# A change to a kernel

A Trainium2 kernel in raw Bass. Each change is traced through the code before it is run; then its result is given, and at the end why.

## The inputs

From the reference program:

~~~python
kernel_name = 'mk_macaron_d1_jaxref_r8_1f7a91'
~~~

The reference program's inputs, by name, type and shape:

~~~text
L0_attn_x: float32 [1, 2048, 128]
L0_attn_in_proj_w: float32 [128, 288]
L0_attn_conv_w: float32 [4, 1, 288]
L0_attn_conv_b: float32 [288]
L0_attn_theta: float32 [1, 1, 32, 4, 4]
L0_attn_decay_slopes: float32 [28]
L0_attn_anchor_slopes: float32 [4]
L0_attn_score_scale: float32 [32]
L0_attn_deriv_logits: float32 [3]
L0_attn_norm_scale: float32 [32]
L0_attn_W_re: float32 [16, 4]
L0_attn_W_im: float32 [16, 4]
L0_attn_out_proj_w: float32 [128, 128]
L0_ffn_gate_w: float32 [8, 128]
L0_ffn_gate_b: float32 [8]
L0_ffn_w1: float32 [8, 512, 128]
L0_ffn_b1: float32 [8, 512]
L0_ffn_w2: float32 [8, 128, 512]
L0_ffn_b2: float32 [8, 128]
~~~

## The kernel

This version passes the check below. Parts that the changes do not touch are left out, as marked.

~~~python
from contextlib import ExitStack
import numpy as np
import concourse.bass as bass
from concourse import mybir
F32 = mybir.dt.float32
BF16 = mybir.dt.bfloat16
I32 = mybir.dt.int32
ALU = mybir.AluOpType
ACT = mybir.ActivationFunctionType
AX = mybir.AxisListType
P = 128
L = 2048
D = 128
NT = L // P
GT = 4
NG = NT // GT
CH = GT * P
E = 8
HID = 512
# ... lines 20 to 25 stand in the diff
ACT_M = (M, M, M, M)
A = 4
CK = 4
PAD = CK - 1
# ... lines 30 to 32 left out
ROUND = 12582912.0
ROUND_POS = 8388608.0
TWO_PI = float(np.nextafter(np.float32(2 * np.pi), np.float32(0)))
# ... lines 36 to 39 left out
        self.engine, self.semaphore, self.count = engine, semaphore, 0
    def did(self, instruction):
        self.count += 1
        instruction.then_inc(self.semaphore, 1)
    def wait(self):
        self.engine.wait_ge(self.semaphore, self.count)
    def then(self, instruction):
        self.did(instruction)
        self.wait()
def build(nc, x, gate_w, gate_b, w1, b1, w2, b2, in_w, conv_w, conv_b, theta, score_par, deriv,
          norm_scale, w_reim, out_w, out):
    with ExitStack() as ctx:
        def sb(name, shape, dt=F32):
            return ctx.enter_context(nc.sbuf_tensor(name, shape, dt))
        def pb(name, shape=(P, 512), dt=F32):
            return ctx.enter_context(nc.psum_tensor(name, list(shape), dt))
        def sem(name):
            return ctx.enter_context(nc.semaphore(name))
# ... lines 58 to 73 stand in the diff
        ns_sb = sb("ns_sb", [P, 2, M])
        wri_sb = sb("wri_sb", [P, 2, M, H])
# ... lines 76 to 81 left out
        ones_b = sb("ones_b", [P, P], BF16)
        rev_e = sb("rev_e", [P, E])
        ones_n = sb("ones_n", [P, P])
        pass_no = sb("pass_no", [P, NPASS])
# ... lines 86 to 88 left out
        half_pi = sb("half_pi", [P, 1])
# ... lines 90 to 96 left out
        rows = sb("rows", [P, NT, 2, D])
# ... lines 98 to 107 left out
        tok_i = sb("tok_i", [P, NT], I32)
# ... lines 109 to 118 stand in the diff
        pw = sx
        val = sb("val", [P, 2, CH])
        gate = sb("gate", [P, NG, CH])
        in_blk = val[:, :, :].rearrange("p i n -> p (i n)").bitcast(BF16)[:, 0:NT * 3 * NT].rearrange(
            "p (n i b) -> p n i b", i=3, b=NT)
        ub = sb("ub", [P, M, CH])
        vb = sb("vb", [P, M, CH])
# ... lines 126 to 143 stand in the diff
        p_t = pb("p_t")
        p_m = pb("p_m")
        p_a = pb("p_a")
        p_b = pb("p_b")
        p_c = pb("p_c")
# ... lines 149 to 155 stand in the diff
        p_hd = (p_y, p_x)
        unread = p_t
        p_turned = lambda q: (p_t, p_d, p_c, p_b)[q % NG] if q < 2 * NG or q == 3 * NG - 1 else p_t
        LOG = p_a[:, 0:P].rearrange("p (n e) -> p n e", e=E)
# ... lines 160 to 162 left out
        SUMS = p_m[:, 3 * P:4 * P]
# ... lines 164 to 167 left out
        s_w1 = sem("s_w1")
        s_w2 = sem("s_w2")
        s_b = sem("s_b")
# ... lines 171 to 180 left out
        th_ready = sem("th_ready")
# ... lines 182 to 185 left out
        rstd_ready = sem("rstd_ready")
# ... lines 187 to 191 left out
        lg_done = sem("lg_done")
# ... lines 193 to 198 stand in the diff
        tok_ready = sem("tok_ready")
# ... lines 200 to 202 left out
        h_done = sem("h_done")
        w1_ready = sem("w1_ready")
        hT_ready = sem("hT_ready")
        y_done = sem("y_done")
        xb_ready = sem("xb_ready")
# ... lines 208 to 215 left out
        zv_done = sem("zv_done")
        zg_done = sem("zg_done")
        pwp_done = sem("pwp_done")
        val_ready = sem("val_ready")
        gate_ready = sem("gate_ready")
        ua_ready = sem("ua_ready")
        v_ready = sem("v_ready")
# ... lines 223 to 225 left out
        r_ready = sem("r_ready")
        abs_ready = sem("abs_ready")
        sin_ready = sem("sin_ready")
        cos_ready = sem("cos_ready")
        g_ready = sem("g_ready")
        im_ready = sem("im_ready")
        re_ready = sem("re_ready")
        re_sums = sem("re_sums")
        im_sums = sem("im_sums")
        sums_ready = sem("sums_ready")
# ... lines 236 to 238 left out
        sq_ready = sem("sq_ready")
# ... lines 240 to 245 stand in the diff
        rsp_done = sem("rsp_done")
        yg_ready = sem("yg_ready")
        yt_ready = sem("yt_ready")
        o_done = sem("o_done")
# ... lines 250 to 255 stand in the diff
                by_v = sum(V_TILES) * f + sum(V_TILES[:g])
                engine.wait_ge(xn_ready, by_v + min(n + 1, V_TILES[g]))
                if n >= V_TILES[g]:
                    engine.wait_ge(xna_ready, GT * q - by_v + n + 1 - V_TILES[g])
            elif g == NG - 1:
                engine.wait_ge(xn_ready, 2 * sum(V_TILES) + n + 1)
# ... lines 262 to 265 left out
        def _(sp):
# ... lines 267 to 273 left out
            for dst, src in ((inw_sb[:, :], in_w),
# ... lines 275 to 277 left out
                             (th_sb[:, :], theta), (sp_sb[:, :], score_par),
                             (dl_sb[:, :], deriv.broadcast_to([P, 3])),
# ... lines 280 to 288 stand in the diff
                    if f == 0:
                        sp.wait_ge(s_x[g], 16)
                        xn_waits(sp, g, GT - 1)
                    else:
                        sp.wait_ge(x_ready, g + 1)
                        xn_waits(sp, 2 * NG + g, GT - 1)
# ... lines 295 to 304 left out
        def _(pool):
# ... lines 306 to 321 left out
            steps.did(g_.memset(xT[:, 0:PAD], 0.0))
# ... lines 323 to 329 stand in the diff
            steps.did(g_.iota(tile_no[:, :], pattern=[[1, NT]], base=0, channel_multiplier=0, allow_small_or_imprecise_dtypes=True))
            g_.iota(head_i[:, :], pattern=[[0, 1]], base=0, channel_multiplier=1).then_inc(const_ready, 1)
# ... lines 332 to 349 left out
            for c in range(NG):
                e = expand[K * c:K * (c + 1), :]
                steps.then(g_.affine_select(out=e, in_=e, compare_op=ALU.is_ge, fill=0.0, base=0, pattern=[[1, P]], channel_multiplier=-H))
# ... lines 353 to 358 stand in the diff
                pool.wait_ge(slot_ready, f + 1)
                col = lambda ap: ap.rearrange("p (n a) -> p n a", a=1).broadcast_to([P, NT, NT])
                g_.tensor_tensor(in_blk[:, :, 0, :], in_blk[:, :, 2, :], col(tile_no[:, :]), ALU.mult).then_inc(in_blk_ready, 1)
            def passes(f):
                dst = (x1_rows, out)[f]
# ... lines 364 to 378 left out
            def polynomial(c):
                x_c = val[:, c % 2, :]
                pool.wait_ge(val_ready, c + 1)
                if c == 0:
                    pool.wait_ge(dmix_ready, 1)
                if c >= 2:
                    pool.wait_ge(g_ready, c - 1)
# ... lines 386 to 406 stand in the diff
        @block.scalar
        def _(act):
            def normalise(f):
                act.wait_ge(rstd_ready, f + 1)
# ... lines 411 to 413 left out
                for g in range(NG):
                    for n in range(GT * g + V_TILES[g], GT * (g + 1)):
                        nc.scalar.activation(xn[:, n, :], xr[:, n, :], ACT.Identity, scale=ln[:, 6, n:n + 1],
                                             bias=ln[:, 3, n:n + 1]).then_inc(xna_ready, 1)
            def expand_rs(c):
                act.wait_ge(root_ready, c + 1)
                if c >= 1:
                    act.wait_ge(rsp_done, c)
# ... lines 422 to 434 stand in the diff
                                         bias=ln[:, 3, n:n + 1]).then_inc(xna_ready, 1)
            def to_free(q):
                g = q % NG
                act.wait_ge(xt_done, q + 1)
                nc.scalar.copy(xT[:, PAD + CH * g:PAD + CH * (g + 1)], p_turned(q)[:, :]).then_inc(xT_ready, 1)
# ... lines 440 to 443 left out
            def roots(f):
                act.wait_ge(var_ready, f + 1)
                nc.scalar.activation(ln[:, 6, :], ln[:, 7, :], ACT.Sqrt).then_inc(sd_ready, 1)
            def time_weights():
                act.wait_ge(pre_dve, 1)
                nc.scalar.activation(ln1[:, 1:2], ln1[:, 0:1], ACT.Exp, scale=-1.0).then_inc(pre_act, 1)
                act.wait_ge(pre_dve, 2)
                nc.scalar.activation(dl_sb[:, :], dl_sb[:, :], ACT.Exp).then_inc(pre_act, 1)
                act.wait_ge(pre_dve, 3)
                nc.scalar.activation(tw[:, :], pos[:, :], ACT.Exp, scale=ln1[:, 0:1]).then_inc(pre_act, 1)
            act.wait_ge(ones_ready, 1)
            nc.scalar.activation(spare[:, :], ones_b[:, 0:1], ACT.Sqrt)
            roots(0)
            normalise(0)
            to_free(0)
            to_free(1)
            act.wait_ge(lgT_done, 1)
            nc.scalar.copy(sx[:, :], p_x[:, :]).then_inc(lgT_ready, 1)
            tokens_in_block(0)
            def passes(f):
                p0, x0 = NPASS * f, NT * f
# ... lines 465 to 488 stand in the diff
                    act.wait_ge(poly_ready, c - 1)
                    act.wait_ge(ua_ready, sum(ACT_M[:c - 1]))
                nc.scalar.activation(val[:, c % 2, :], p_a[:, :], ACT.Identity, bias=cbv_sb[:, 0:1]).then_inc(val_ready, 1)
            def score_copy():
                act.wait_ge(s_done, 1)
                nc.scalar.copy(zs[:, 0:PAD], p_y[:, 0:PAD]).then_inc(zs_ready, 1)
                nc.scalar.copy(zs[:, PAD:PAD + CH], p_x[:, :]).then_inc(zs_ready, 1)
            def score_exp():
                act.wait_ge(sx_ready, 1)
                nc.scalar.activation(sx[:, :], sx[:, :], ACT.Exp).then_inc(ex_ready, 1)
            def gates(c):
                act.wait_ge(zg_done, c + 1)
# ... lines 501 to 526 stand in the diff
            def real_squares(c):
                if c >= 1:
                    act.wait_ge(parts_done, c)
                act.wait_ge(re_sums, M * (c + 1))
                nc.scalar.activation(sq[:, 0:M, :], num[:, 0:M, :], ACT.Square).then_inc(sq_ready, 1)
            def imag_squares(c):
                act.wait_ge(im_sums, M * (c + 1))
                nc.scalar.activation(sq[:, M:2 * M, :], num[:, M:2 * M, :], ACT.Square).then_inc(sq_ready, 1)
            def folded_squares(c):
                act.wait_ge(parts_done, c + 1)
                if c >= 1:
                    act.wait_ge(sq_done, c)
                nc.scalar.copy(parts[:, :], p_m[:, :]).then_inc(parts_ready, 1)
            passes(0)
            time_weights()
            nc.scalar.activation(spare[:, :], ones_b[:, 0:1], ACT.Sqrt)
            roots(1)
            normalise(1)
# ... lines 545 to 587 stand in the diff
            passes(1)
        @block.tensor
        def _(pe):
            mm = nc.tensor.matmul
            def keep_warm(n):
                ones = ones_b[:, :].rearrange("p (a n) -> p a n", a=1).broadcast_to([P, GT, P])
                for _ in range(n):
                    mm(p_b[:, :], ones_b[:, :], ones, start=True, stop=True)
            def turn(q):
                if 2 * NG < q < 3 * NG - 1:
                    pe.wait_ge(xT_ready, q - NG)
                for n in range(GT):
                    xn_waits(pe, q, n)
                    last = nc.tensor.transpose(p_turned(q)[:, P * n:P * (n + 1)], xn[:, GT * (q % NG) + n, :], ident[:, :])
                last.then_inc(xt_done, 1)
# ... lines 603 to 636 left out
            def slot_tokens(f):
                pe.wait_ge(in_blk_ready, 2 * (f + 1))
                for n in range(NT):
                    if n % (NT // 2) == 0:
                        pe.wait_ge(in_slot_ready, 2 * f + n // (NT // 2) + 1)
                    last = mm(p_c[:, 0:2 * NT], in_slot[:, :, n], in_blk[:, n, 0:2, :].rearrange("p i b -> p (i b)"),
                              start=(n == 0), stop=(n == NT - 1))
                last.then_inc(inv_done, 1)
            def passes(f):
                p0, x0 = NPASS * f, NT * f
# ... lines 647 to 661 stand in the diff
                    pe.wait_ge(hT_ready, p0 + i + 1)
                    if p0 + i >= 2:
                        pe.wait_ge(yb_ready, p0 + i - 1)
                    for j in range(HC):
                        last = mm(p_ys[i % 2][:, 0:P], hT[:, i % 2, P * j:P * (j + 1)],
                                  w2_sb[:, bass.ds(e, 1), j, :].rearrange("p a d -> p (a d)"),
# ... lines 668 to 692 stand in the diff
                    last = mm(p_a[:, :], cw_sb[:, j, 0:D], xT[:, CH * c + j:CH * c + j + CH], start=(j == 0), stop=(j == CK - 1))
                last.then_inc(zv_done, 1)
            def project_gates(c):
                if c >= 1:
                    pe.wait_ge(gate_ready, c)
                for j in range(CK):
                    last = mm(p_b[:, :], cw_sb[:, j, D:2 * D], xT[:, CH * c + j:CH * c + j + CH], start=(j == 0), stop=(j == CK - 1))
                last.then_inc(zg_done, 1)
            def spread(dst, src):
                return nc.tensor.transpose(dst, src.rearrange("p k h -> p (k h)"), ident[:, :])
            def weights(c):
                pe.wait_ge(pw_ready, 1)
                if c >= 1:
                    pe.wait_ge(g_ready, c)
                rows_c = slice(K * c, K * (c + 1))
                mm(p_c[:, :], expand[rows_c, :], pw[rows_c, :], start=True, stop=True).then_inc(pwp_done, 1)
# ... lines 709 to 726 left out
            def square_sums(c):
                pe.wait_ge(parts_ready, c + 1)
                for n in range(GT):
                    last = mm(SUMS[:, K * n:K * (n + 1)], parts[:, P * n:P * (n + 1)], fold[:, :], start=True, stop=True)
                last.then_inc(sq_done, 1)
# ... lines 732 to 739 left out
            def head(c, i):
                if i < M:
                    pe.wait_ge(re_sums, M * c + i + 1)
                else:
                    pe.wait_ge(im_sums, M * c + i - M + 1)
                return mm(p_hd[c % 2][:, :], wbd_sb[:, i, :, :].rearrange("p k h -> p (k h)"), num[:, i, :],
                          start=(i == 0), stop=(i == 2 * M - 1))
            def real_heads(c):
                if c >= 2:
                    pe.wait_ge(yt_ready, c - 1)
# ... lines 750 to 760 stand in the diff
                pe.wait_ge(yt_ready, c + 1)
                if c >= 1:
                    pe.wait_ge(x_ready, c)
                for n in range(GT):
                    last = mm(p_d[:, P * n:P * (n + 1)], ygt_of(c)[:, P * n:P * (n + 1)], ow_sb[:, :], start=True, stop=True)
# ... lines 766 to 770 left out
            for q in range(NG):
# ... lines 772 to 834 stand in the diff
        @block.vector
        def _(dve):
            steps, roots = Steps(dve, dve_step), Steps(dve, root_ready)
            v = nc.vector
            ts, tt, stt = v.tensor_scalar, v.tensor_tensor, v.scalar_tensor_tensor
            def over(ap, n):
                return ap.rearrange("p (a m) -> p a m", a=1).broadcast_to([ap.shape[0], n, ap.shape[1]])
# ... lines 842 to 880 left out
            def route(f):
# ... lines 882 to 912 left out
                steps.then(tt(past[:, :, :], each(pass_no[:, :], CUTS), over(cut8[:, 2, :], NPASS), ALU.is_ge))
                steps.then(v.tensor_reduce(pass_f[:, 0, :], past[:, :, :], AX.X, ALU.add))
# ... lines 915 to 922 stand in the diff
                steps.then(tt(past[:, :, :], each(pass_f[:, 2, :], CUTS), over(cuts, NPASS), ALU.is_ge))
                steps.then(v.tensor_reduce(pass_f[:, 3, :], past[:, :, :], AX.X, ALU.add))
                steps.then(tt(maskh[:, :], pass_f[:, 3, :], pass_f[:, 0, :], ALU.is_equal))
                steps.then(ts(maskh[:, :], maskh[:, :], 0.5, None, ALU.mult))
# ... lines 927 to 951 stand in the diff
                    dve.wait_ge(xb_ready, p0 + min(i + 2, NPASS))
                    if i == NPASS - 1:
                        dve.wait_ge(yb_ready, p0 + i)
# ... lines 955 to 970 stand in the diff
                dve.wait_ge(const_ready, 1)
                ts(ln1[:, 0:1].bitcast(I32), slope.bitcast(I32), 0x7FFFFFFF, None, ALU.bitwise_and).then_inc(pre_dve, 1)
                steps.then(v.tensor_reduce(dmix[:, 0:1], dl_sb[:, :], AX.X, ALU.max))
                ts(dl_sb[:, :], dl_sb[:, :], dmix[:, 0:1], None, ALU.subtract).then_inc(pre_dve, 1)
# ... lines 975 to 1003 left out
            def score_weights():
# ... lines 1005 to 1010 left out
                ts(sx[:, :], sx[:, :], 20.0, None, ALU.min).then_inc(sx_ready, 1)
            def time_weights():
                dve.wait_ge(ex_ready, 1)
# ... lines 1014 to 1021 stand in the diff
                if c >= 1:
# ... lines 1023 to 1051 stand in the diff
                tt(xr[:, t, :], xr[:, t, :], p_d[:, :].rearrange("p (n d) -> p n d", d=D), ALU.add).then_inc(x_ready, 1)
            def group_stats(c):
                dve.wait_ge(x_ready, c + 1)
                row_stats(GT * c, GT)
            def invert_sums(c):
# ... lines 1057 to 1063 stand in the diff
                v.reciprocal(ln[:, 7, at], ln[:, 5, at]).then_inc(var_ready, 1)
            def shifts(i, n0, nt):
                at = slice(n0, n0 + nt)
                dve.wait_ge(sd_ready, 2 + i + 1)
# ... lines 1068 to 1074 stand in the diff
            def gate_heads(c):
                dve.wait_ge(w_done, c + 1)
                dve.wait_ge(gate_ready, c + 1)
# ... lines 1078 to 1084 left out
            def to_free(q):
                g = q % NG
                dve.wait_ge(xt_done, q + 1)
                v.tensor_copy(xT[:, PAD + CH * g:PAD + CH * (g + 1)], p_turned(q)[:, :]).then_inc(xTv_ready, 1)
# ... lines 1089 to 1097 left out
            norm(1)
# ... lines 1099 to 1131 stand in the diff
            norm_last()
# ... lines 1133 to 1169 left out
~~~

## The check

Each version is built for the chip and then run in the instruction-level simulator with its race detector on. The run must end, and the outputs must be finite and agree with the reference within bounds. A version can fail by a data race, a semaphore race, a deadlock, NaN or inf, wrong values, a read of memory that it has not written, or a refusal by the build. The simulator fills memory that was never written with NaN and refuses most reads of bytes that still belong to an earlier tile.

## Change 1, to the kernel above

~~~diff
--- before.py
+++ after.py
@@ -20,6 +20,8 @@
 HC = HID // P
 CUTS = E - 1
 NPASS = NT + CUTS
+FEW = 8
+WID = HID + HC + D
 K = 32
 H = D // K
 M = 4
@@ -58,16 +60,16 @@
         pairs = nc.dram_tensor("pairs", (L, 2 * D), F32, kind="Internal").ap()
         x1_rows = nc.dram_tensor("x1_rows", (L, D), F32, kind="Internal").ap()
         pairs_v = pairs.rearrange("(n p) (i d) -> p n i d", p=P, i=2)
-        w1_sb = sb("w1_sb", [P, E, HID])
+        w1_sb = sb("w1_sb", [P, E, WID])
         w2_sb = sb("w2_sb", [P, E, HC, D])
         b1_sb = sb("b1_sb", [P, E, HC])
-        b2_sb = sb("b2_sb", [P, E, D])
         gw_sb = sb("gw_sb", [P, K])
         gb_sb = sb("gb_sb", [P, E])
         inw_sb = sb("inw_sb", [P, TOTAL])
         cw_sb = sb("cw_sb", [P, CK, 2 * D])
         cbv_sb = sb("cbv_sb", [P, 2])
         th_sb = sb("th_sb", [P, M])
+        thb_sb = sb("thb_sb", [P, M])
         sp_sb = sb("sp_sb", [P, CK + 3])
         dl_sb = sb("dl_sb", [P, 3])
         dmix = sb("dmix", [P, 8])
@@ -109,10 +111,10 @@
         past = sb("past", [P, NPASS, CUTS])
         pass_f = sb("pass_f", [P, 4, NPASS])
         maskh = sb("maskh", [P, NPASS])
-        exp_i = sb("exp_i", [P, NPASS], I32)
-        blk_i = sb("blk_i", [P, NPASS], I32)
+        exp_i = sb("exp_i", [P, NPASS + 1], I32)
+        blk_i = sb("blk_i", [P, NPASS + 1], I32)
         xT = sb("xT", [P, PAD + L])
-        w1_now = sb("w1_now", [P, 2, HID])
+        w1_now = sb("w1_now", [P, 3, WID])
         hT = sb("hT", [P, 2, HID])
         zs = sb("zs", [P, PAD + CH])
         sx = sb("sx", [P, CH])
@@ -126,18 +128,17 @@
         sn = rows[:, NT // 2:NT, :, :].rearrange("p n i d -> p (n i d)").rearrange("p (m t) -> p m t", m=M)
         cs = sb("cs", [P, M, CH])
         ga = sb("ga", [P, 2, CH])
-        g_sb = w1_now[:, 1, :]
+        g_sb = w1_now[:, 2, 0:CH]
         den = sb("den", [P, CH])
         pos = den
         earlier = sb("earlier", [P, P])
         imb = sb("imb", [P, M, CH])
         xsT = imb[:, :, :].rearrange("p m (g t) -> p (m g) t", t=P)
         num = sb("num", [P, 2 * M, CH])
-        carry = sb("carry", [P, 2 * M, 1])
+        spare = sb("spare", [P, 1])
         sq = sb("sq", [P, 2 * M, CH])
         sums_inv = sb("sums_inv", [P, P])
         parts = sb("parts", [P, CH])
-        spare = sb("spare", [P, 1])
         rs = rows[:, 0:2, :, :].rearrange("p r i (k h) -> p (r i) k h", h=H)
         ln1 = sb("ln1", [P, 5])
         slope = sp_sb[:, CK + 2:CK + 3]
@@ -149,7 +150,7 @@
         p_d = pb("p_d")
         p_y = pb("p_y")
         p_x = pb("p_x")
-        in_slot = w1_now[:, :, :].rearrange("p i n -> p (i n)").bitcast(BF16).rearrange("p (s n) -> p s n", n=NT)
+        in_slot = w1_now[:, :, :].rearrange("p i n -> p (i n)")[:, 0:P * NT // 2].bitcast(BF16).rearrange("p (s n) -> p s n", n=NT)
         INV = p_c[:, 0:2 * NT].rearrange("p (i b) -> p i b", b=NT)
         p_h = (p_a, p_b)
         p_xs, p_ys = (p_x, p_t), (p_y, p_m)
@@ -193,6 +194,7 @@
         oh_ready = sem("oh_ready")
         rank_done = sem("rank_done")
         slot_ready = sem("slot_ready")
+        b1_ready = sem("b1_ready")
         in_blk_ready = sem("in_blk_ready")
         in_slot_ready = sem("in_slot_ready")
         inv_done = sem("inv_done")
@@ -240,6 +242,7 @@
         var_ready = sem("var_ready")
         sd_ready = sem("sd_ready")
         w_done = sem("w_done")
+        w_real = sem("w_real")
         sq_done = sem("sq_done")
         root_ready = sem("root_ready")
         rs_ready = sem("rs_ready")
@@ -250,6 +253,11 @@
         dve_step = sem("dve_step")
         pool_step = sem("pool_step")
         N_SMALL = 10 * 16
+        def numbers(engine, table, i, top):
+            _, values = nc.values_load_multi_w_load_instructions(
+                table[0:1, i:min(i + FEW, NPASS)], engines=(engine,), min_val=0, max_val=top,
+                skip_runtime_bounds_check_because="the pass tables are counts of comparisons, between 0 and their limit by construction")
+            return list(values)
         def xn_waits(engine, q, n):
             f, g = divmod(q, NG)
             if f < 2:
@@ -280,9 +288,9 @@
                              (ns_sb[:, :, :], norm_scale), (wri_sb[:, :, :, :], w_reim),
                              (ow_sb[:, :], out_w)):
                 sp.dma_start(dst, src).then_inc(s_small, 16)
-            sp.dma_start(w1_sb[:, :, :], w1).then_inc(s_w1, 16)
+            sp.dma_start(w1_sb[:, :, 0:HID], w1).then_inc(s_w1, 16)
             sp.dma_start(b1_sb[:, :, :], b1).then_inc(s_b, 16)
-            sp.dma_start(b2_sb[:, :, :].rearrange("p e d -> p (e d)"), b2.broadcast_to([P, E * D])).then_inc(s_b, 16)
+            sp.dma_start(w1_sb[:, :, HID + HC:WID], b2.rearrange("a (e d) -> a e d", e=E).broadcast_to([P, E, D])).then_inc(s_b, 16)
             def store_pairs(f):
                 for g in range(NG):
                     t = slice(GT * g, GT * (g + 1))
@@ -323,7 +331,6 @@
             steps.did(g_.memset(ones_n[:, :], 1.0))
             steps.did(g_.memset(half_pi[:, :], float(np.pi / 2)))
             steps.did(g_.memset(round_c[:, :], ROUND))
-            steps.did(g_.memset(carry[:, :, :], 0.0))
             steps.did(g_.iota(rev_e[:, :], pattern=[[-1, E]], base=E, channel_multiplier=0, allow_small_or_imprecise_dtypes=True))
             steps.did(g_.iota(pass_no[:, :], pattern=[[1, NPASS]], base=0, channel_multiplier=0, allow_small_or_imprecise_dtypes=True))
             steps.did(g_.iota(tok_no[:, :], pattern=[[0, 1]], base=0, channel_multiplier=1, allow_small_or_imprecise_dtypes=True))
@@ -353,6 +360,8 @@
                 steps.then(g_.affine_select(out=e, in_=e, compare_op=ALU.is_ge, fill=0.0, base=H - 1, pattern=[[-1, P]], channel_multiplier=H))
             pool.wait_ge(s_small, N_SMALL)
             g_.tensor_scalar(th_sb[:, :], th_sb[:, :], float(1 / (2 * np.pi)), 0.0, ALU.mult, ALU.add).then_inc(th_ready, 1)
+            pool.wait_ge(th_ready, 1)
+            g_.tensor_scalar(thb_sb[:, :], th_sb[:, :], cbv_sb[:, 0:1], 0.0, ALU.mult, ALU.add).then_inc(th_ready, 1)
             g_.tensor_tensor(wri_sb[:, :, :, :], wri_sb[:, :, :, :],
                              ns_sb[:, :, :].rearrange("p r (m a) -> p r m a", a=1).broadcast_to([P, 2, M, H]), ALU.mult).then_inc(wri_ready, 1)
             def token_blocks(f):
@@ -386,21 +395,41 @@
                 ga_c = ga[:, c % 2, :]
                 steps.then(g_.tensor_scalar(ga_c, x_c, dmix[:, 6:7], dmix[:, 4:5], ALU.mult, ALU.add))
                 g_.tensor_tensor(ga_c, ga_c, x_c, ALU.mult).then_inc(poly_ready, 1)
+            def phases(c):
+                pool.wait_ge(val_ready, c + 1)
+                pool.wait_ge(r_ready, M + c - 1)
+                for m in range(M):
+                    g_.tensor_scalar(ub[:, m, :], val[:, c % 2, :], th_sb[:, m:m + 1], 0.0, ALU.mult, ALU.add).then_inc(ua_ready, 1)
+            def times_envelope(dst, src):
+                return g_.tensor_tensor(dst[:, :, :], src[:, :, :],
+                                        g_sb.rearrange("p (a m) -> p a m", a=1).broadcast_to([P, M, CH]), ALU.mult)
+            def real(c):
+                pool.wait_ge(cos_ready, c + 2)
+                pool.wait_ge(g_ready, c + 1)
+                times_envelope(cs, cs).then_inc(re_ready, 1)
             def imag(c):
                 pool.wait_ge(sin_ready, c + 1)
-                pool.wait_ge(re_ready, c + 1)
-                if c >= 1:
+                if c == 0:
+                    pool.wait_ge(re_ready, 2)
+                else:
                     pool.wait_ge(im_sums, M * c)
-                g_.tensor_tensor(imb[:, :, :], sn[:, :, :], g_sb.rearrange("p (a m) -> p a m", a=1).broadcast_to([P, M, CH]),
-                                 ALU.mult).then_inc(im_ready, 1)
+                times_envelope(imb, sn).then_inc(im_ready, 1)
             token_blocks(0)
+            pool.wait_ge(s_b, 32)
+            g_.tensor_copy(w1_sb[:, :, HID:HID + HC], b1_sb[:, :, :]).then_inc(b1_ready, 1)
             passes(0)
             polynomial(0)
+            imag(0)
             polynomial(1)
-            for c in range(NG):
+            for c in range(1, NG):
+                if c + 1 < NG:
+                    phases(c + 1)
+                if c >= 2:
+                    polynomial(c)
+                real(c)
+                if c == 1:
+                    polynomial(2)
                 imag(c)
-                if c + 2 < NG:
-                    polynomial(c + 2)
             token_blocks(1)
             passes(1)
             pool.wait_ge(s_scat, 16 * 2 * NT)
@@ -422,13 +451,15 @@
                 nc.scalar.activation(rs[:, :, :, :].rearrange("p n k h -> p (n k) h"),
                                      sums_inv[:, :].rearrange("p (m a) -> p m a", a=1).broadcast_to([P, P, H]),
                                      ACT.Sqrt, scale=1.0 / S_DIV).then_inc(rs_ready, 1)
+            def root_table():
+                nc.scalar.activation(spare[:, :], half_pi[:, :], ACT.Sqrt)
             def trig_table():
                 nc.scalar.activation(spare[:, :], half_pi[:, :], ACT.Sin)
             def group_roots(i, at):
                 act.wait_ge(var_ready, 2 + i + 1)
                 nc.scalar.activation(ln[:, 6, at], ln[:, 7, at], ACT.Sqrt).then_inc(sd_ready, 1)
             def normalise_group(g):
-                act.wait_ge(rstd_ready, 3 + g // 2)
+                act.wait_ge(rstd_ready, 3 + g)
                 act.wait_ge(xt_done, 2 * NG)
                 for n in range(GT * g, GT * (g + 1)):
                     nc.scalar.activation(xn[:, n, :], xr[:, n, :], ACT.Identity, scale=ln[:, 6, n:n + 1],
@@ -465,24 +496,24 @@
                 def copy_x(b):
                     act.wait_ge(tx_done, x0 + b + 1)
                     nc.scalar.copy(xsT[:, b, :], p_xs[b % 2][:, 0:P]).then_inc(xsT_ready, 1)
-                def expert(i):
-                    return act.value_load(exp_i[0:1, i:i + 1], min_val=0, max_val=E - 1)
                 def copy_w1(i, e):
-                    if p0 + i >= 2:
-                        act.wait_ge(h_done, p0 + i - 1)
-                    nc.scalar.copy(w1_now[:, i % 2, :], w1_sb[:, bass.ds(e, 1), :].rearrange("p a h -> p (a h)")).then_inc(w1_ready, 1)
+                    if p0 + i >= 3:
+                        act.wait_ge(xb_ready, p0 + i - 2)
+                    nc.scalar.copy(w1_now[:, i % 3, :], w1_sb[:, bass.ds(e, 1), :].rearrange("p a h -> p (a h)")).then_inc(w1_ready, 1)
                 act.wait_ge(ids_ready, f + 1)
+                es = [e for i in range(0, NPASS, FEW) for e in numbers(mybir.EngineType.Activation, exp_i, i, E - 1)]
                 if f == 0:
                     act.wait_ge(s_w1, 16)
+                    act.wait_ge(s_b, 32)
+                    act.wait_ge(b1_ready, 1)
                 act.wait_ge(tok_ready, f + 1)
                 for i in range(NPASS):
-                    e = expert(i)
                     if i < 2:
-                        copy_w1(i, e)
+                        copy_w1(i, es[i])
                     if i < NT:
                         copy_x(i)
                     if i >= 2:
-                        copy_w1(i, e)
+                        copy_w1(i, es[i])
             def values(c):
                 act.wait_ge(zv_done, c + 1)
                 if c >= 2:
@@ -501,26 +532,38 @@
                 nc.scalar.activation(gate[:, c, :], p_b[:, :], ACT.Silu, bias=cbv_sb[:, 1:2]).then_inc(gate_ready, 1)
             def phases(c):
                 act.wait_ge(val_ready, c + 1)
-                if c >= 1:
-                    act.wait_ge(r_ready, c)
+                act.wait_ge(r_ready, M + c - 1)
                 act.wait_ge(th_ready, 1)
                 for m in range(M - ACT_M[c], M):
                     nc.scalar.activation(ub[:, m, :], val[:, c % 2, :], ACT.Identity, scale=th_sb[:, m:m + 1]).then_inc(ua_ready, 1)
+            def first_phases(m0):
+                act.wait_ge(zv_done, 1)
+                act.wait_ge(th_ready, 2)
+                for m in range(m0, m0 + 2):
+                    nc.scalar.activation(ub[:, m, :], p_a[:, :], ACT.Identity, scale=th_sb[:, m:m + 1],
+                                         bias=thb_sb[:, m:m + 1]).then_inc(ua_ready, 1)
+            def first_cosine(m0):
+                half = cs[:, m0:m0 + 2, :]
+                act.wait_ge(r_ready, m0 + 2)
+                nc.scalar.activation(half, vb[:, m0:m0 + 2, :], ACT.Abs).then_inc(abs_ready, 1)
+                act.wait_ge(abs_ready, m0 // 2 + 1)
+                nc.scalar.activation(half, half, ACT.Sin, scale=-TWO_PI, bias=half_pi[:, :]).then_inc(cos_ready, 1)
+            def first_sine():
+                act.wait_ge(r_ready, M)
+                nc.scalar.activation(sn[:, :, :], vb[:, :, :], ACT.Sin, scale=-TWO_PI).then_inc(sin_ready, 1)
             def round_phase(c):
                 act.wait_ge(ua_ready, sum(ACT_M[:c + 1]))
-                if c >= 1:
-                    act.wait_ge(sin_ready, c)
+                act.wait_ge(sin_ready, c)
                 nc.scalar.activation(vb[:, :, :], ub[:, :, :], ACT.Identity, bias=round_c[:, :]).then_inc(v_ready, 1)
-            def trig(c):
-                act.wait_ge(r_ready, c + 1)
-                if c >= 1:
-                    act.wait_ge(re_sums, M * c)
+            def cosine(c):
+                act.wait_ge(r_ready, M + c)
+                act.wait_ge(re_sums, M * c)
                 nc.scalar.activation(cs[:, :, :], vb[:, :, :], ACT.Abs).then_inc(abs_ready, 1)
-                if c >= 1:
-                    act.wait_ge(im_ready, c)
+                act.wait_ge(abs_ready, c + 2)
+                nc.scalar.activation(cs[:, :, :], cs[:, :, :], ACT.Sin, scale=-TWO_PI, bias=half_pi[:, :]).then_inc(cos_ready, 1)
+            def sine(c):
+                act.wait_ge(im_ready, c)
                 nc.scalar.activation(sn[:, :, :], vb[:, :, :], ACT.Sin, scale=-TWO_PI).then_inc(sin_ready, 1)
-                act.wait_ge(abs_ready, c + 1)
-                nc.scalar.activation(cs[:, :, :], cs[:, :, :], ACT.Sin, scale=-TWO_PI, bias=half_pi[:, :]).then_inc(cos_ready, 1)
             def den_squares():
                 act.wait_ge(den_ready, 1)
                 nc.scalar.activation(den[:, :], den[:, :], ACT.Square, scale=float(np.sqrt(EPS / S_DIV))).then_inc(den2_ready, 1)
@@ -545,43 +588,53 @@
             to_free(NG)
             to_free(NG + 1)
             nc.scalar.activation(spare[:, :], ones_b[:, 0:1], ACT.Exp)
+            score_copy()
             values(0)
-            score_copy()
-            phases(0)
-            round_phase(0)
+            first_phases(0)
             score_exp()
+            first_phases(2)
+            gates(0)
+            first_cosine(0)
+            first_cosine(2)
+            first_sine()
             values(1)
-            gates(0)
-            trig(0)
             phases(1)
             round_phase(1)
-            den_squares()
+            real_squares(0)
             values(2)
             gates(1)
-            for c in range(NG):
-                if c >= 1:
-                    expand_rs(c - 1)
-                if 1 <= c < NG - 1:
+            cosine(1)
+            sine(1)
+            den_squares()
+            imag_squares(0)
+            values(NG - 1)
+            round_phase(2)
+            for c in range(1, NG):
+                folded_squares(c - 1)
+                if c + 1 < NG:
+                    gates(c + 1)
+                root_table()
+                if c == NG - 1:
+                    group_roots(0, slice(0, GT))
+                expand_rs(c - 1)
+                if c + 1 < NG:
                     trig_table()
+                    cosine(c + 1)
+                else:
+                    normalise_group(0)
                 real_squares(c)
+                imag_squares(c)
                 if c + 1 < NG:
-                    trig(c + 1)
-                imag_squares(c)
-                if c + 3 < NG:
-                    values(c + 3)
-                if c + 2 < NG:
-                    phases(c + 2)
-                folded_squares(c)
+                    sine(c + 1)
                 if c + 2 < NG:
                     round_phase(c + 2)
-                    gates(c + 2)
-            group_roots(0, slice(0, 2 * GT))
+            to_free(2 * NG)
+            folded_squares(NG - 1)
             expand_rs(NG - 1)
-            normalise_group(0)
+            group_roots(1, slice(GT, 2 * GT))
             normalise_group(1)
-            to_free(2 * NG)
             to_free(2 * NG + 1)
-            group_roots(1, slice(2 * GT, NT))
+            group_roots(2, slice(2 * GT, NT))
             normalise_group(NG - 2)
             to_free(3 * NG - 2)
             tokens_in_block(1)
@@ -647,15 +700,11 @@
                 def turn_x(b):
                     pe.wait_ge(s_rows[b], 16 * (f + 1))
                     nc.tensor.transpose(p_xs[b % 2][:, 0:P], rows[:, b, 0, :], ident[:, :]).then_inc(tx_done, 1)
-                def expert(i):
-                    return pe.value_load(exp_i[0:1, i:i + 1], min_val=0, max_val=E - 1)
-                def sorted_block(i):
-                    return pe.value_load(blk_i[0:1, i:i + 1], min_val=0, max_val=NT - 1)
                 def hidden(i, b):
                     pe.wait_ge(xsT_ready, x0 + min(i, NT - 1) + 1)
                     pe.wait_ge(w1_ready, p0 + i + 1)
                     for j in range(HC):
-                        last = mm(p_h[i % 2][:, P * j:P * (j + 1)], w1_now[:, i % 2, P * j:P * (j + 1)],
+                        last = mm(p_h[i % 2][:, P * j:P * (j + 1)], w1_now[:, i % 3, P * j:P * (j + 1)],
                                   xsT[:, bass.ds(b, 1), :].rearrange("p a n -> p (a n)"), start=True, stop=True)
                     last.then_inc(h_done, 1)
                 def expert_out(i, e):
@@ -668,25 +717,33 @@
                                   start=(j == 0), stop=(j == HC - 1))
                     last.then_inc(y_done, 1)
                 pe.wait_ge(ids_ready, f + 1)
+                bs = numbers(mybir.EngineType.PE, blk_i, 0, NT - 1)
+                es = numbers(mybir.EngineType.PE, exp_i, 0, E - 1)
                 turn_x(0)
                 turn_x(1)
-                hidden(0, sorted_block(0))
+                hidden(0, bs[0])
+                bs += numbers(mybir.EngineType.PE, blk_i, FEW, NT - 1)
                 pe.wait_ge(s_w2, 16)
                 for i in range(NPASS):
-                    e = expert(i)
-                    if i + 1 < NPASS:
-                        b = sorted_block(i + 1)
                     if i + 2 < NT:
                         turn_x(i + 2)
                     if i + 1 < NPASS:
-                        hidden(i + 1, b)
-                    expert_out(i, e)
+                        hidden(i + 1, bs[i + 1])
+                    expert_out(i, es[i])
+                    if i == 0:
+                        es += numbers(mybir.EngineType.PE, exp_i, FEW, E - 1)
+                    if i == 1:
+                        bs += numbers(mybir.EngineType.PE, blk_i, 2 * FEW, NT - 1)
+                    if i == 2:
+                        es += numbers(mybir.EngineType.PE, exp_i, 2 * FEW, E - 1)
             def scores():
                 for c in range(NG):
                     mm(p_x[K * c:K * (c + 1), :], inw_sb[:, 2 * D:TOTAL], xT[:, PAD + CH * c:PAD + CH * (c + 1)], start=True, stop=True)
                     last = mm(p_y[K * c:K * (c + 1), 0:PAD], inw_sb[:, 2 * D:TOTAL], xT[:, CH * c:CH * c + PAD], start=True, stop=True)
                 last.then_inc(s_done, 1)
             def project_values(c):
+                if c == 1:
+                    pe.wait_ge(ua_ready, M)
                 if c >= 1:
                     pe.wait_ge(val_ready, c)
                 for j in range(CK):
@@ -750,11 +807,12 @@
                 else:
                     pe.wait_ge(zs_ready, 2)
                 for i in range(M):
-                    head(c, i)
+                    if c >= 1 and i == M // 2:
+                        square_sums(c - 1)
+                    last = head(c, i)
+                last.then_inc(w_real, 1)
             def imag_heads(c):
                 for i in range(M, 2 * M):
-                    if c == NG - 1 and i == 2 * M - 1:
-                        square_parts(c, (1,))
                     last = head(c, i)
                 last.then_inc(w_done, 1)
             def outputs(c):
@@ -772,63 +830,63 @@
                 turn(q)
             all_logits()
             ranks(0)
-            keep_warm(18)
+            keep_warm(10)
             slot_tokens(0)
             keep_warm(16)
             passes(0)
             pe.wait_ge(s_x1[0], 16)
-            keep_warm(24)
+            keep_warm(20)
             turn(NG)
             turn(NG + 1)
             turn(NG + 2)
             turn(NG + 3)
             pe.wait_ge(wz_ready, 1)
             pe.wait_ge(wbd_ready, 2 * M)
-            xT_wait(NG)
-            project_values(0)
             xT_wait(NG + 1)
             xT_wait(2 * NG - 1)
             scores()
-            project_values(1)
+            project_values(0)
             project_gates(0)
             weights(0)
+            project_values(1)
+            weights(1)
+            project_gates(1)
             project_values(2)
             group_sums()
-            weights(1)
-            project_gates(1)
-            project_values(3)
             for c in range(NG):
                 real_heads(c)
                 if c >= 1:
                     spread_rs(c - 1)
+                if c == 0:
+                    project_values(NG - 1)
+                elif c + 1 < NG:
+                    project_gates(c + 1)
                 if c + 2 < NG:
-                    project_gates(c + 2)
+                    weights(c + 2)
                 if c == NG - 1:
                     square_parts(c, (0,))
                 imag_heads(c)
+                if c == NG - 1:
+                    square_parts(c, (1,))
+                if c >= 1:
+                    outputs(c - 1)
                 if c < NG - 1:
                     square_parts(c)
-                    if c >= 1:
-                        outputs(c - 1)
-                    if c + 2 < NG:
-                        weights(c + 2)
-                square_sums(c)
-            outputs(NG - 2)
+            turn(2 * NG)
+            square_sums(NG - 1)
             spread_rs(NG - 1)
-            pe.wait_ge(gate_ready, NG)
-            keep_warm(4)
-            turn(2 * NG)
             outputs(NG - 1)
             turn(2 * NG + 1)
+            pe.wait_ge(gate_ready, NG)
             logits(2 * NG)
             logits(2 * NG + 1)
-            keep_warm(18)
+            keep_warm(6)
             turn(3 * NG - 2)
             turn(3 * NG - 1)
             logits(3 * NG - 2)
             logits(3 * NG - 1)
             ranks(1)
-            keep_warm(17)
+            keep_warm(10)
             slot_tokens(1)
             keep_warm(20)
             passes(1)
@@ -915,8 +973,8 @@
                 dve.wait_ge(inv_done, f + 1)
                 steps.then(ts(inv[:, :], INV[:, 0, :], float(P), None, ALU.mult))
                 tt(tok_i[:, :], inv[:, :], INV[:, 1, :], ALU.add).then_inc(tok_ready, 1)
-                steps.did(v.tensor_copy(exp_i[:, :], pass_f[:, 0, :]))
-                steps.then(tt(blk_i[:, :], pass_no[:, :], pass_f[:, 0, :], ALU.subtract))
+                steps.did(v.tensor_copy(exp_i[:, 0:NPASS], pass_f[:, 0, :]))
+                steps.then(tt(blk_i[:, 0:NPASS], pass_no[:, :], pass_f[:, 0, :], ALU.subtract))
                 tt(pass_f[:, 1, :], pass_no[:, :], pass_f[:, 0, :], ALU.subtract).then_inc(ids_ready, 1)
                 dve.wait_ge(ids_ready, f + 1)
                 steps.then(ts(pass_f[:, 2, :], pass_f[:, 1, :], float(P), tok_no[:, 0:1], ALU.mult, ALU.add))
@@ -927,25 +985,22 @@
                 dve.wait_ge(tok_ready, f + 1)
             def passes(f):
                 p0 = NPASS * f
-                def expert(i):
-                    return dve.value_load(exp_i[0:1, i:i + 1], min_val=0, max_val=E - 1)
-                def sorted_row(i):
-                    b = dve.value_load(blk_i[0:1, i:i + 1], min_val=0, max_val=NT - 1)
-                    return rows[:, bass.ds(b, 1), 1, :].rearrange("p a d -> p (a d)")
-                def relu(i, e):
+                def relu(i):
                     dve.wait_ge(h_done, p0 + i + 1)
+                    if i == 0:
+                        dve.wait_ge(w1_ready, p0 + 1)
                     if p0 + i >= 2:
                         dve.wait_ge(y_done, p0 + i - 1)
                     for j in range(HC):
                         last = ts(hT[:, i % 2, P * j:P * (j + 1)], p_h[i % 2][:, P * j:P * (j + 1)],
-                                  b1_sb[:, bass.ds(e, 1), j], 0.0, ALU.add, ALU.max)
+                                  w1_now[:, i % 3, HID + j:HID + j + 1], 0.0, ALU.add, ALU.max)
                     last.then_inc(hT_ready, 1)
-                def add_bias(i, e, x):
+                def add_bias(i, x):
                     if i == 1:
                         dve.wait_ge(xb_ready, p0 + 1)
                     if i >= 2:
                         dve.wait_ge(yb_ready, p0 + i - 1)
-                    stt(x, b2_sb[:, bass.ds(e, 1), :].rearrange("p a d -> p (a d)"), maskh[:, i:i + 1], x,
+                    stt(x, w1_now[:, i % 3, HID + HC:WID], maskh[:, i:i + 1], x,
                         ALU.mult, ALU.add).then_inc(xb_ready, 1)
                 def add_out(i, x):
                     dve.wait_ge(y_done, p0 + i + 1)
@@ -955,16 +1010,15 @@
                     stt(x, p_ys[i % 2][:, 0:P], maskh[:, i:i + 1], x, ALU.mult, ALU.add).then_inc(yb_ready, 1)
                 if f == 0:
                     dve.wait_ge(s_b, 32)
-                e, x = expert(0), sorted_row(0)
-                relu(0, e)
-                add_bias(0, e, x)
+                bs = [b for i in range(0, NPASS, FEW) for b in numbers(mybir.EngineType.DVE, blk_i, i, NT - 1)]
+                xs = [rows[:, bass.ds(b, 1), 1, :].rearrange("p a d -> p (a d)") for b in bs]
+                relu(0)
+                add_bias(0, xs[0])
                 for i in range(NPASS):
                     if i + 1 < NPASS:
-                        e, x_next = expert(i + 1), sorted_row(i + 1)
-                        relu(i + 1, e)
-                        add_bias(i + 1, e, x_next)
-                    add_out(i, x)
-                    x = x_next
+                        relu(i + 1)
+                        add_bias(i + 1, xs[i + 1])
+                    add_out(i, xs[i])
             def time_axis():
                 dve.wait_ge(s_small, N_SMALL)
                 dve.wait_ge(pos_ready, NG)
@@ -1014,8 +1068,20 @@
                 dve.wait_ge(pre_act, 3)
                 tt(pw[:, :], sx[:, :], tw[:, :], ALU.mult).then_inc(pw_ready, 1)
             def reduce_phase(c):
-                dve.wait_ge(v_ready, c + 1)
+                dve.wait_ge(v_ready, c)
                 stt(vb[:, :, :], vb[:, :, :], ROUND, ub[:, :, :], ALU.subtract, ALU.subtract).then_inc(r_ready, 1)
+            def first_reduce(m):
+                dve.wait_ge(ua_ready, m + 1)
+                steps.then(ts(vb[:, m, :], ub[:, m, :], ROUND, ROUND, ALU.add, ALU.subtract))
+                tt(vb[:, m, :], vb[:, m, :], ub[:, m, :], ALU.subtract).then_inc(r_ready, 1)
+            def first_real(m0):
+                half = cs[:, m0:m0 + 2, :]
+                dve.wait_ge(cos_ready, m0 // 2 + 1)
+                dve.wait_ge(g_ready, 1)
+                tt(half, half, over(g_sb, 2), ALU.mult).then_inc(re_ready, 1)
+                dve.wait_ge(re_ready, m0 // 2 + 1)
+                for m in range(m0, m0 + 2):
+                    v.tensor_tensor_scan(num[:, m, :], cs[:, m, :], unread[:, :], 0.0, ALU.add, ALU.bypass).then_inc(re_sums, 1)
             def envelope(c):
                 dve.wait_ge(poly_ready, c + 1)
                 dve.wait_ge(pwp_done, c + 1)
@@ -1023,29 +1089,23 @@
                     dve.wait_ge(im_ready, c)
                 stt(g_sb, ga[:, c % 2, :], dmix[:, 3:4], p_c[:, :], ALU.add, ALU.mult).then_inc(g_ready, 1)
             def den_sums():
-                v.tensor_tensor_scan(den[:, :], pw[:, :], pw[:, :], 0.0, ALU.add, ALU.bypass).then_inc(sums_ready, 1)
+                v.tensor_tensor_scan(den[:, :], pw[:, :], unread[:, :], 0.0, ALU.add, ALU.bypass).then_inc(sums_ready, 1)
+            def den_floor():
                 dve.wait_ge(before_done, 1)
                 ts(den[:, :], den[:, :], BEFORE, 1e-4, ALU.add, ALU.max).then_inc(den_ready, 1)
-            def real(c):
-                dve.wait_ge(cos_ready, c + 1)
-                dve.wait_ge(g_ready, c + 1)
-                tt(cs[:, :, :], cs[:, :, :], over(g_sb, M), ALU.mult).then_inc(re_ready, 1)
             def real_sums(c):
-                dve.wait_ge(re_ready, c + 1)
-                if c >= 1:
-                    dve.wait_ge(sq_ready, 2 * c - 1)
+                dve.wait_ge(re_ready, c + 2)
+                dve.wait_ge(sq_ready, 2 * c - 1)
+                dve.wait_ge(w_real, c)
+                for m in range(M):
+                    v.tensor_tensor_scan(num[:, m, :], cs[:, m, :], unread[:, :], num[:, m, CH - 1:CH] if c else 0.0, ALU.add, ALU.bypass).then_inc(re_sums, 1)
+            def imag_sums(c):
+                dve.wait_ge(im_ready, c + 1)
+                if c >= 1:
+                    dve.wait_ge(sq_ready, 2 * c)
                     dve.wait_ge(w_done, c)
                 for m in range(M):
-                    v.tensor_tensor_scan(num[:, m, :], cs[:, m, :], unread[:, :], carry[:, m, :], ALU.add, ALU.bypass).then_inc(re_sums, 1)
-            def imag_sums(c):
-                dve.wait_ge(im_ready, c + 1)
-                if c >= 1:
-                    dve.wait_ge(sq_ready, 2 * c)
-                for m in range(M):
-                    v.tensor_tensor_scan(num[:, M + m, :], imb[:, m, :], unread[:, :], carry[:, M + m, :], ALU.add, ALU.bypass).then_inc(im_sums, 1)
-                dve.wait_ge(re_sums, M * (c + 1))
-                dve.wait_ge(im_sums, M * (c + 1))
-                steps.then(v.tensor_copy(carry[:, 0:2 * M, :], num[:, 0:2 * M, CH - 1:CH]))
+                    v.tensor_tensor_scan(num[:, M + m, :], imb[:, m, :], unread[:, :], num[:, M + m, CH - 1:CH] if c else 0.0, ALU.add, ALU.bypass).then_inc(im_sums, 1)
             def attend(c):
                 dve.wait_ge(o_done, c + 1)
                 t = slice(GT * c, GT * (c + 1))
@@ -1057,7 +1117,7 @@
                 dve.wait_ge(sq_done, c + 1)
                 if c >= 1:
                     dve.wait_ge(rs_ready, c)
-                roots.did(v.reciprocal(sums_inv[:, :], SUMS))
+                v.reciprocal(sums_inv[:, :], SUMS).then_inc(root_ready, 1)
             def invert_variances(n0, nt):
                 at = slice(n0, n0 + nt)
                 moments(n0, nt, ln[:, 5, at])
@@ -1068,7 +1128,7 @@
                 stt(ln[:, 3, at], ln[:, 4, at], -1.0, ln[:, 6, at], ALU.mult, ALU.mult).then_inc(rstd_ready, 1)
             def norm_last():
                 invert_variances(2 * GT, 2 * GT)
-                shifts(1, 2 * GT, 2 * GT)
+                shifts(2, 2 * GT, 2 * GT)
                 dve.wait_ge(xt_done, 2 * NG)
                 normalise(3 * NG - 1, NT - GT, ln[:, 6, :], NT - GT)
                 to_free(3 * NG - 1)
@@ -1099,33 +1159,43 @@
             to_free(NG + 2)
             to_free(NG + 3)
             score_weights()
-            reduce_phase(0)
+            first_reduce(0)
+            first_reduce(1)
             time_weights()
+            first_reduce(2)
+            first_reduce(3)
             envelope(0)
+            first_real(0)
+            first_real(2)
             den_sums()
-            real(0)
             for c in range(NG):
-                if c >= 1:
+                if c:
+                    real_sums(c)
                     invert_sums(c - 1)
-                real_sums(c)
+                if c == NG - 1:
+                    shifts(0, 0, GT)
                 if c + 1 < NG:
                     reduce_phase(c + 1)
+                if c == 0:
+                    den_floor()
+                if c + 1 < NG:
+                    envelope(c + 1)
                 imag_sums(c)
+                if c >= 2:
+                    attend(c - 2)
                 if c >= 1:
                     gate_heads(c - 1)
                     scale_heads(c - 1)
                 if c >= 2:
-                    attend(c - 2)
                     group_stats(c - 2)
-                if c + 1 < NG:
-                    envelope(c + 1)
-                    real(c + 1)
-            invert_variances(0, 2 * GT)
+                if c == 2:
+                    invert_variances(0, GT)
             gate_heads(NG - 1)
             invert_sums(NG - 1)
-            shifts(0, 0, 2 * GT)
             attend(NG - 2)
             group_stats(NG - 2)
+            invert_variances(GT, GT)
+            shifts(1, GT, GT)
             scale_heads(NG - 1)
             attend(NG - 1)
             group_stats(NG - 1)
~~~

### Trace

1. Hunks in order.
- Constants: `FEW = 8`, `WID = 512+4+128 = 644`.
- Buffers: `w1_sb` is widened to hold b1 and b2, `b2_sb` is gone, `thb_sb` is new, `exp_i`/`blk_i` get 24 columns, and `w1_now` becomes `[P, 3, 644]`.
- Aliases: `g_sb` is `w1_now[:, 2, 0:CH]`; `carry` is removed; `in_slot` is cut to 1024 words.
- Semaphores: `b1_ready` and `w_real` are new. `numbers` loads several registers.
- SP: w1 and b2 land in slices of `w1_sb`.
- Pool: `thb_sb`, the b1 copy, `phases`, `real`, and a new loop order.
- ACT: `root_table`, a three-slot `copy_w1`, `first_*`, `cosine`/`sine`, and a new loop order.
- PE: batched loads, `project_values(1)` waits on `ua_ready`, `square_sums(c-1)` sits inside `real_heads`, and the loop order is new.
- DVE: bias comes from `w1_now`; `first_reduce`, `first_real` and `den_floor` are new, scans are seeded from `num`, and the loop order is new.

2. Space: `w1_sb` grows by 8·132·4 = 4224 bytes and `b2_sb` frees 4096. `w1_now` grows from 4096 to 7728, and the rest is tens of bytes. Growth is about 3.7 KiB. The total cannot be formed from printed lines.

3. Does `in_slot` fit beside `g_sb`? 128·16/2 = 1024 words cover slot 0 (644) and 380 words of slot 1. `g_sb` is in slot 2, so they are disjoint.

4. Are bias bytes written before use? Pool waits `s_b` 32, copies b1 and increments `b1_ready`. ACT waits `s_w1` 16, `s_b` 32 and `b1_ready` 1 before `copy_w1`. All 644 columns are written.

5. Slot reuse in the passes: `copy_w1(3)` waits `xb_ready` 1, which is `add_bias(0)`. That follows `relu(0)` on DVE, and `relu(0)` waited `h_done` 1. For i=22 in block 0 it waits `xb_ready` 20, which is `add_bias(19)`, slot 1; 22%3 = 1 as well. In block 1, i=0 waits `xb_ready` 21, and slot 0 was last used by pass 21. `copy_w1` also waits `tok_ready` 2, and `route(1)` follows block 0 on DVE. Reuse is ordered.

6. Batched loads: starts 0, 8, 16 give 8+8+7 = 23 values; column 23 is never read. PE has `bs` 0..7 for `hidden(1..7)`, and the later batches arrive at i=0, 1, 2, before they are needed. Whether the registers suffice is not printed.

7. First phases: ACT makes `ua_ready` 1..4 from `p_a`, with bias `thb_sb` = theta·conv bias, ordered by `th_ready` 2. `project_values(1)` waits `ua_ready` 4 before overwriting `p_a`. Four `first_reduce` calls make `r_ready` 4. `phases(1)` waits 4, Pool `phases(2)` waits 5, and that 5 comes from `reduce_phase(1)`. The two incrementing engines are therefore ordered on `ua_ready`.

8. Cosine counts: `first_cosine` makes `cos_ready` 1 and 2, `cosine(1)` makes 3, and `real(1)` waits 3. `re_ready` is 2 after `first_real`, then 3, and `real_sums(1)` waits 3. `abs_ready` waits are 1, 2, 3. These agree.

9. Envelope reuse: `envelope(1)` waits `im_ready` 1, the last Pool reader in that round. For later rounds the Pool `real(c-1)` reader is covered on DVE by `real_sums(c-1)`, which waits `re_ready`. This closes too.

10. Is `unread = p_t` safe near `turn(2 * NG)`, which writes `p_t`? That turn follows `imag_heads(3)` on PE, whose heads wait `im_sums` up to 16, after all scans. No collision there. `group_sums` now follows `weights(1)`, and `den_floor` follows `first_real`; the bank of `BEFORE` is in left-out lines, so its overlap stays open.

11. Run the prologue across queues. PE: `project_values(0)`, `project_gates(0)` (`zg_done` 1), `weights(0)`, `project_values(1)`, `weights(1)`, `project_gates(1)` (`zg_done` 2), `project_values(2)`, `group_sums`. ACT passes `gates(0)`, `values(1)`, `phases(1)`, `round_phase(1)`, `real_squares(0)`, `values(2)`, `gates(1)`, `cosine(1)`, and `sine(1)` with `im_ready` 1 from Pool `imag(0)`. Each wait has its producer ahead of it.

12. PE trip c=0: `real_heads(0)`, `project_values(3)`, `weights(2)` (`g_ready` 2 from `envelope(1)`), `imag_heads(0)`, `square_parts(0)`. ACT does `den_squares`, `imag_squares(0)`, `values(3)` and `round_phase(2)`; `ua_ready` 12 comes from Pool `phases(2)`, which needs `val_ready` 3 and `r_ready` 5, both available. No stop yet.

13. ACT trip c=1 in order: `folded_squares(0)`, `gates(2)`, `root_table()`, `expand_rs(0)`. `gates(2)` starts with `act.wait_ge(zg_done, c + 1)`, that is 3. Who makes the third increment? `project_gates` is called for 0 and 1 in the prologue. In the loop c=0 takes `project_values(NG - 1)`, so the third call is `project_gates(c + 1)` at c=1.

14. PE trip c=1 in order: `real_heads(1)`, `spread_rs(0)`, `project_gates(2)`. In `real_heads(1)`, heads 0 and 1 need `re_sums` 5 and 6, reachable through Pool `real(1)` and `real_sums(1)`. `square_sums(0)` needs `parts_ready` 1, which `folded_squares(0)` gives before `gates(2)`. So PE reaches `spread_rs(0)`.

15. What does `spread_rs(0)` need? Its body is left out. `spread` transposes a source of k and h axes, and `rs` is the matching buffer, written only by `expand_rs` with `.then_inc(rs_ready, 1)`. `expand_rs(c)` waits `rsp_done` c before rewriting `rs`, so `rsp_done` marks `spread_rs` finishing with it. Ordered correctly, `spread_rs(0)` must wait `rs_ready` 1.

16. That increment is in ACT `expand_rs(0)`, queued after `gates(2)`. `gates(2)` waits `zg_done` 3 from `project_gates(2)`, queued on PE after `spread_rs(0)`. ACT waits for PE and PE waits for ACT, and no other engine increments either semaphore. Could the old order have had this? It had `project_gates(2)` at PE c=0, and ACT ran `expand_rs(c - 1)` first in the trip. The cycle is new.

17. Could another fault be met earlier? DVE `invert_sums(0)` has `sq_done` 1 and runs. The rest up to this point had its producers, apart from the unseen `BEFORE` bank. Without the unseen `rs_ready` wait the transpose would instead read `rs` before `expand_rs(0)` writes it, but the passing version needs that wait.

18. Weighing: the cycle ACT `gates(2)` → PE `project_gates(2)` → PE `spread_rs(0)` → ACT `expand_rs(0)` → behind `gates(2)` holds on every schedule, since both queues are in order. The open points (`BEFORE` bank, SBUF total, registers) are only possible. The forecast is a hang in loop trip 1.

Verdict before the run: it deadlocks (chance of passing: 6 in 100).

### Result

The version failed with a data race.

~~~text
RaceCondition: Single-core race (core 0)
WRITE(ga) without proper synchronization with prior op READ(ga) which is DVE instruction #315, but this WRITE is only synchronized with DVE instructions through #314.
Prior Instruction I-4769 : DVE TensorScalarPtr wait:S[im_ready]>=2 out=[dt.float32@w1_now_set+1288:[[1932, 128], [1, 512]]] in=[dt.float32@ga_set:[[1024, 128], [1, 512]], dt.float32@dmix_set+3:[[8, 128], [1, 1]], dt.float32@p_c_set:[[512, 128], [1, 512]]] op0=AluOpType.add reverse0=False op1=AluOpType.mult reverse1=False apply_transpose=False is_tensor_scalar_addr=False is_scalar_tensor_tensor=True is_tensor_tensor_scan=False negate_second_output=False  update:S[g_ready]++1
Current Instruction I-362 :  PL TensorScalarPtr wait:S[g_ready]>=1 out=[dt.float32@ga_set:[[1024, 128], [1, 512]]] in=[dt.float32@val_set:[[1024, 128], [1, 512]], dt.float32@dmix_set+6:[[8, 128], [1, 1]], dt.float32@dmix_set+4:[[8, 128], [1, 1]]] op0=AluOpType.mult reverse0=False op1=AluOpType.add reverse1=False apply_transpose=False is_tensor_scalar_addr=False is_scalar_tensor_tensor=False is_tensor_tensor_scan=False negate_second_output=False  update:S[pool_step]++1
~~~

## Trying a fix

The prior operation is DVE envelope(2): it waits im_ready 2 and reads ga half 0. The current one is a Pool polynomial(2) write of that half, waiting only g_ready 1. Pool calls polynomial(2) twice: at c=1 by `if c == 1:`, then at c=2 by the added `if c >= 2:`. The first call's poly_ready 3 releases envelope(2); the second rewrites ga beneath its read and makes a false poly_ready 4. A repair needs each chunk once. Starting the general call at 3 keeps the early call, before imag(1). Steps 13 to 16 also name an ACT/PE cycle in trip 1. It likely survives, since left-out spread_rs likely waits rs_ready. Moving gates behind expand_rs breaks it without altering PE bank order.

~~~diff
--- before.py
+++ after.py
@@ -425,5 +425,5 @@
                 if c + 1 < NG:
                     phases(c + 1)
-                if c >= 2:
+                if c > 2:
                     polynomial(c)
                 real(c)
@@ -612,6 +612,4 @@
             for c in range(1, NG):
                 folded_squares(c - 1)
-                if c + 1 < NG:
-                    gates(c + 1)
                 root_table()
                 if c == NG - 1:
@@ -619,4 +617,5 @@
                 expand_rs(c - 1)
                 if c + 1 < NG:
+                    gates(c + 1)
                     trig_table()
                     cosine(c + 1)
~~~

The polynomial calls become 0, 1, 2, 3, so poly_ready 3 and 4 each mark their own chunk, and g_ready 1 and 2 cover the reuse of both ga halves. With expand_rs(0) ahead of gates(2), PE can pass spread_rs(0) and reach project_gates(2). gate_ready 3 comes later, but its printed consumers follow. Left-out bank waits and later trips, never yet run, could hide another fault; a pass is more likely than not. Chance of passing: 77 in 100.

The patched version passed the check.

The run confirms both hunks together; no run tested either alone, and the patched version was not run on a chip. The first hunk cures the race by dropping the duplicate call. The second hunk rests on a guess at left-out `spread_rs` and gives up the place of `gates(c + 1)` before `expand_rs(c - 1)`.

## Why change 1 failed

A rewrite of a `ga` slot must be ordered after that slot's last reader. The rule follows from the code: two slots serve four chunks. Before the change, each chunk had one call. Chunks 2 and 3 came from `polynomial(c + 2)` behind `imag(c)`, and their `g_ready` waits named the `envelope` two chunks back.

A chip would be exposed too, since the Trainium skill's architecture page has engines run in parallel, ordered only by semaphores. Without the cycle of steps 13 to 16, `envelope(3)` could also accept slot 1 still holding `polynomial(1)` (not run).

The trace in hindsight. Steps 7, 12 and 14 used single calls of the Pool loop, but no step walked it in order. Step 1 reduced it to "a new loop order". Step 9 checked reuse of `g_sb` but not of `ga`. Step 17 then claimed "The rest up to this point had its producers", without listing the calls. Listing them for c = 1, 2, 3 gives polynomials 2, 2, 3, with the waits `g_ready` 1, 1, 2. That is visible in the diff and in the printed `polynomial`, and both sides are reachable before the ACT loop's trip 1 completes.

The cycle of steps 13 to 16 was not what the run met. It is likely real, but step 18's "holds on every schedule" rested on an inferred `rs_ready` wait. The patched version does not have that cycle, since `gates(c + 1)` now follows `expand_rs(c - 1)`; no run had the first hunk without this one, so the hang itself was never shown.

Step 6 is slightly off: the second `blk_i` batch is loaded before the PE loop, not inside it.

To carry over. When a loop that refills a double buffer is split into conditional calls, list the argument of every call over all trips; where readers count one increment per index, each index must occur once, and its waits must order it after the last reader of that slot.
